# A change to a kernel

A Trainium2 kernel in raw Bass for eight cores. Each change is traced through the code before it is run; then its result is given, and at the end why.

## The inputs

From the reference program:

~~~python
kernel_name = 'mk_seq_preln_d1_jaxref_1024_7ed302'
def setup_inputs(seed: int = 0):
    np.random.seed(seed)
    _w = jnp.asarray
    def _L0_attn_setup():
        import jax, jax.numpy as jnp
        import numpy as np
        H = 16
        LN_EPS = 1e-05
        def _layernorm(x, g, b):
            mu = jnp.mean(x, axis=-1, keepdims=True)
            var = jnp.mean(jnp.square(x - mu), axis=-1, keepdims=True)
            return (x - mu) * jax.lax.rsqrt(var + LN_EPS) * g + b
        key = jax.random.key(seed)
        ks = jax.random.split(key, 4)
        B, T, D = (32, 1024, 1024)
        s = 1.0 / np.sqrt(D)
        return {'x': jax.random.normal(ks[0], (B, T, D), dtype=jnp.float32), 'ln_g': jnp.ones((D,), jnp.float32), 'ln_b': jnp.zeros((D,), jnp.float32), 'Wq': jax.random.normal(ks[1], (D, D), dtype=jnp.float32) * s, 'bq': jnp.zeros((D,), jnp.float32), 'Wk': jax.random.normal(ks[2], (D, D), dtype=jnp.float32) * s, 'bk': jnp.zeros((D,), jnp.float32), 'Wv': jax.random.normal(ks[3], (D, D), dtype=jnp.float32) * s, 'bv': jnp.zeros((D,), jnp.float32)}
    _L0_attn_in = _L0_attn_setup()
    def _L0_ffn_setup():
        import jax, jax.numpy as jnp
        import numpy as np
        DIM = 1024
        HIDDEN = 3072
        SCALE = 1.0 / 127.0
        def _dequant(w_int, dtype):
            return w_int.astype(dtype) * jnp.asarray(SCALE, dtype)
        key = jax.random.key(seed)
        k_x, k_g, k_u, k_d = jax.random.split(key, 4)
        x = jax.random.normal(k_x, (4, 2048, DIM), dtype=jnp.float32)
        w_gate = jax.random.randint(k_g, (HIDDEN, DIM), -127, 128, dtype=jnp.int32)
        w_up = jax.random.randint(k_u, (HIDDEN, DIM), -127, 128, dtype=jnp.int32)
        w_down = jax.random.randint(k_d, (DIM, HIDDEN), -127, 128, dtype=jnp.int32)
        return {'x': x, 'w_gate': w_gate, 'w_up': w_up, 'w_down': w_down}
    _L0_ffn_in = _L0_ffn_setup()
    _d = {
        "L0_attn_x": _L0_attn_in["x"],
        "L0_attn_ln_g": _L0_attn_in["ln_g"],
        "L0_attn_ln_b": _L0_attn_in["ln_b"],
        "L0_attn_Wq": _L0_attn_in["Wq"],
        "L0_attn_bq": _L0_attn_in["bq"],
        "L0_attn_Wk": _L0_attn_in["Wk"],
        "L0_attn_bk": _L0_attn_in["bk"],
        "L0_attn_Wv": _L0_attn_in["Wv"],
        "L0_attn_bv": _L0_attn_in["bv"],
        "L0_ffn_w_gate": _L0_ffn_in["w_gate"],
        "L0_ffn_w_up": _L0_ffn_in["w_up"],
        "L0_ffn_w_down": _L0_ffn_in["w_down"],
    }
    _x0 = _d["L0_attn_x"]
    _d["L0_attn_x"] = jax.random.normal(jax.random.fold_in(jax.random.key(seed), 1), (16, 2048, 1024), dtype=_x0.dtype)
    del _x0
    return _d
~~~

## The kernel

This version passes the check below. Parts that the changes do not touch are left out, as marked.

~~~python
import numpy as np
import concourse.bass as bass
import concourse.mybir as mybir
from concourse.bass_utils import run_bass_kernel_spmd
F32 = mybir.dt.float32
BF16 = mybir.dt.bfloat16
I32 = mybir.dt.int32
AF = mybir.ActivationFunctionType
AX = mybir.AxisListType
OP = mybir.AluOpType
NCORES = 8
T = 2048
D = 1024
HID = 3072
NSEQ = 2
TOK = NSEQ * T
NCH = TOK // 128
CPS = T // 128
NDT = D // 128
NHC = HID // 128
NBLK = TOK // 512
NPAIR = NHC // 2
NSB = TOK // 1024
# ... lines 24 to 30 stand in the diff
BSUM = {1: (11, 22, OP.add), 3: (12, 22, OP.subtract), 4: (21, 11, OP.subtract),
        6: (11, 12, OP.add), 7: (21, 22, OP.add)}
APLAIN = {3: 11, 4: 22}
BPLAIN = {2: 11, 5: 22}
APLACE = {1: 0, 2: 1, 5: 2, 6: 3, 7: 4, 3: 5, 4: 6}
BPLACE = {1: 0, 3: 1, 4: 2, 6: 3, 7: 4, 2: 5, 5: 6}
WBLOCK = {11: 5, 22: 6, 12: 7, 21: 8}
class Prog:
# ... lines 39 to 56 left out
    def op(self, eng, fn, *after, signal=True):
        if not signal:
            self.queue[eng].append((_flat(after), fn, None, 0))
            return None
        h, tok = self._bump(self.SIGNAL[eng], 1)
        self.queue[eng].append((_flat(after), fn, h, 1))
        return tok
    def dma(self, eng, sem, out, in_, *after):
        h, tok = self._bump("d_" + sem, 16)
        self.queue[eng].append((_flat(after), lambda e: e.dma_start(out=out, in_=in_), h, 16))
        return tok
# ... lines 68 to 85 left out
def _flat(tokens):
    out = []
    for t in tokens:
        if t is None:
            continue
        if not isinstance(t, tuple) or not isinstance(t[0], str):
            out.extend(_flat(t))
        else:
            out.append(t)
    return out
class Slots:
    def __init__(self, n):
        self.n = n
        self.free = [[] for _ in range(n)]
def build():
    nc = bass.Bass("TRN2", target_bir_lowering=False)
    def din(name, shape, dt=F32):
        return nc.dram_tensor(name, shape, dt, kind="ExternalInput").ap()
    def scratch(name, shape, dt):
        return nc.dram_tensor(name, shape, dt, kind="Internal").ap()
    x_in = din("x", [TOK, D])
    g_in = din("ln_g", [128, NDT])
    b_in = din("ln_b", [128, NDT])
    w_in = {w: din("W" + w, [NDT, 128, D]) for w in "qkv"}
    bq_in = din("bq", [128, NDT])
    bk_in = din("bk", [D])
    bv_in = din("bv", [D])
    wgu_in = din("wgu", [NPAIR, 2, 128, 4 * 512], I32)
    wd_in = din("wd", [NPAIR, 128, 4 * 512], I32)
    ident_in = din("ident", [128, 128])
    out_hbm = nc.dram_tensor("out", [TOK, D], F32, kind="ExternalOutput").ap()
    s_wgu = scratch("s_wgu", [NPAIR, 2, 128, 7 * 512], BF16)
# ... lines 118 to 124 stand in the diff
    s_m = scratch("s_m", [NSEQ, D], F32)
    arena = nc.alloc_sbuf_tensor("arena", [128, 207 * KB], mybir.dt.uint8)
    base = nc.lookup_mloc(arena).addr
    def A(name, shape, dt, kb):
        return nc.alloc_sbuf_tensor_at(name, shape, dt, offset=base + int(kb * KB)).ap()
    ident = A("ident_f", [128, 128], F32, 0)
    ones = A("ones", [128, 128], F32, 0.5)
    identb = A("ident_b", [128, 128], BF16, 1)
    st = A("st", [128, NCH, 12], F32, 1.25)
    st3 = A("st3", [128, NCH, 6], F32, 2.75)
# ... lines 135 to 144 left out
    x0 = A("x0", [128, 2, D], F32, 16.5)
    t0 = A("t0", [128, D], F32, 24.5)
    hl0 = A("hl0", [128, 2, D], BF16, 28.5)
    kst = A("kst", [128, 2, D], F32, 32.5)
    kmax = A("kmax", [128, NSEQ, D], F32, 40.5)
    ek = A("ek", [128, 2, D], F32, 32.5)
    vs = A("vs", [128, 2, D], F32, 40.5)
    esum = A("esum", [128, D], F32, 48.5)
    qc = A("qc", [128, 2, NDT, 128], F32, 24.5)
    rb = A("rb", [128, D], F32, 32.5)
    yt = A("yt", [128, D], F32, 36.5)
    ty = A("ty", [128, D], F32, 40.5)
    nb = A("nb", [128, 4, 512], F32, 44.5)
    nsum = A("nsum", [128, 2, 512], F32, 116.5)
    npr = A("npr", [128, 2, 2, 512], BF16, 120.5)
    wb = [A(f"wb{i}", [128, 9, 512], BF16, kb) for i, kb in enumerate((160.5, 169.5, 16.5))]
    wsl = [A(f"w{i}", [128, 2, NDT, D], BF16, 52.5 + 32 * i) for i in range(2)]
    stage = A("stage", [128, 2, D], F32, 116.5)
    acc = A("acc", [128, D], F32, 124.5)
    xt = A("xt", [128, 8, 2, NDT, 128], BF16, 128.5)
    x1 = A("x1", [128, 2, D], F32, 160.5)
    wkst = A("wkst", [128, NDT, D], F32, 84.5)
    t1 = A("t1", [128, D], F32, 168.5)
    hl1 = A("hl1", [128, 2, D], BF16, 172.5)
    bk_bc = A("bk_bc", [128, D], F32, 176.5)
    bv_bc = A("bv_bc", [128, D], F32, 180.5)
# ... lines 171 to 189 stand in the diff
    pbb = [pb[6 + v].bitcast(BF16) for v in range(2)]
    P = Prog(nc)
    pfree = [[] for _ in range(8)]
    turn = [0]
    def next_bank():
        i = turn[0] % 4
# ... lines 196 to 200 left out
    def group(pairs, *after, bank=None):
        i = next_bank() if bank is None else bank
        tok = None
        for n, (lhsT, rhs) in enumerate(pairs):
            last = n == len(pairs) - 1
            tok = mm(pb[i], lhsT, rhs, n == 0, last, *((list(after) + pfree[i]) if n == 0 else ()),
                     signal=last)
        return i, tok
    def dve(fn, *after):
        return P.op("vector", fn, *after)
    def act(fn, *after):
        return P.op("scalar", fn, *after)
    def pool(fn, *after):
        return P.op("gpsimd", fn, *after)
    xs = Slots(4)
    xtok = {}
    def load_x(c, i):
        xtok[c] = P.dma("sync", f"x{i}", xbuf(i), x_in[c * 128:(c + 1) * 128, :], xs.free[i])
    load_x(0, 0)
    c_id = P.dma("gpsimd", "c0", ident, ident_in[:, :])
    c_g = P.dma("scalar", "c1", g_col, g_in[:, :])
    c_b = P.dma("scalar", "c2", b_col, b_in[:, :])
# ... lines 223 to 225 left out
    def moments(src, dst, i, *after):
        a = dve(lambda e: e.bn_stats(out=bst[:, i, 0:6], in_=src[:, 0:512]), *after, bfree[i])
        b = dve(lambda e: e.bn_stats(out=bst[:, i, 6:12], in_=src[:, 512:1024]))
# ... lines 229 to 232 left out
    def stats(c, i):
# ... lines 234 to 236 left out
        v = dve(lambda e: e.tensor_scalar(out=s[:, 3:4], in0=s[:, 1:2], scalar1=1.0 + EPS,
                                          scalar2=EPS * EPS, op0=OP.mult, op1=OP.add))
        r = act(lambda e: e.activation(out=s[:, 4:6], in_=s[:, 2:4], func=AF.Sqrt), v)
        q = dve(lambda e: e.reciprocal(out=s[:, 6:8], in_=s[:, 4:6]), r)
        n = dve(lambda e: e.tensor_scalar(out=s[:, 8:10], in0=s[:, 6:8], scalar1=s[:, 0:1],
                                          scalar2=-1.0, op0=OP.mult, op1=OP.mult), q)
        o = dve(lambda e: e.tensor_scalar_add(out=s[:, 10:11], in0=s[:, 6:7], scalar1=1.0))
        return n, o
    tbuf = (t0, t1)
    hlbuf = (hl0, hl1)
    tfree = [[], []]
    hlfree = [[], []]
    def normal(src, scale, shift, j, *after):
# ... lines 250 to 257 stand in the diff
        hl = hlbuf[j]
        out = []
        for v in range(2):
            for k in range(NDT):
                tok = P.op("tensor", lambda e, v=v, k=k: e.transpose(
                    pbb[v][:, k * 128:(k + 1) * 128], hl[:, v, k * 128:(k + 1) * 128], identb),
                    *((ready, c_idb, pfree[6 + v]) if k == 0 else ()), signal=k == NDT - 1)
            flat = dst[:, v].rearrange("p a b -> p (a b)")
            if v == 0:
                m = act(lambda e, flat=flat, v=v: e.copy(flat, pbb[v]), tok, *after)
            else:
                m = dve(lambda e, flat=flat, v=v: e.tensor_copy(out=flat, in_=pbb[v]), tok, *after)
            pfree[6 + v] = [m]
            out.append(m)
        hlfree[j] = [tok]
        return out
    stg = Slots(2)
# ... lines 275 to 277 left out
    def weight_pair(w, slot, k, buf, ld):
        hi = act(lambda e: e.activation(out=wsl[slot][:, 0, k, :], in_=buf, func=AF.Copy,
                                        scale=g_col[:, k:k + 1]), ld, c_g, wfree[slot])
        lo = dve(lambda e: e.scalar_tensor_tensor(out=wsl[slot][:, 1, k, :], in0=buf,
                                                  scalar=g_col[:, k:k + 1], in1=wsl[slot][:, 0, k, :],
                                                  op0=OP.mult, op1=OP.subtract), hi)
        wtok[w].append(lo)
# ... lines 285 to 300 left out
        stg.free[i] = [wtok[w][-1]]
    wsum = {}
    wtok = {w: [] for w in "qkv"}
    def bias_row(w, dst, src, banks=(None, None)):
# ... lines 305 to 324 left out
        pfree[i] = [m]
        accfree = [tok]
        return m
    def project(w, slot, tile, h, *after, bank=None):
        hs = slice(h * 512, (h + 1) * 512)
        pairs = []
        for k in range(NDT):
            for a, b in ((0, 0), (0, 1), (1, 0)):
                pairs.append((tile[:, a, k, :], wsl[slot][:, b, k, hs]))
        return group(pairs, wtok[w][-1], *after, bank=bank)
    wbs = Slots(3)
# ... lines 336 to 339 left out
    NPIECE = 3 * NPAIR
    def piece_load(n):
        i = n % 3
        src = wgu_in[n // 2, n % 2] if n < 2 * NPAIR else wd_in[n - 2 * NPAIR]
        wbl[n] = P.dma("gpsimd", f"wb{i}", wb[i][:, 5:9, :].rearrange("p a b -> p (a b)"), src, wbs.free[i])
    def piece_sum(n):
        buf = wb[n % 3]
        sums, place = (ASUM, APLACE) if n < 2 * NPAIR else (BSUM, BPLACE)
        wbsum[n] = [dve(lambda e, m=m, a=a, b=b, op=op: e.tensor_tensor(
            out=buf[:, place[m], :], in0=buf[:, WBLOCK[a], :], in1=buf[:, WBLOCK[b], :], op=op),
            wbl[n], wbs.free[n % 3]) for m, (a, b, op) in sums.items()]
    def piece_store(n):
        i = n % 3
        if n < 2 * NPAIR:
            t = P.dma("sync", f"wbs{i}", s_wgu[n // 2, n % 2], wb[i][:, 0:7, :].rearrange("p a b -> p (a b)"),
                      wbsum[n])
            wgu_st[n] = t
        else:
            t = P.dma("sync", f"wbs{i}", s_wd[:, :, n - 2 * NPAIR, :].transpose([1, 0, 2]), wb[i][:, 0:7, :],
# ... lines 359 to 371 stand in the diff
    c_bk = None
    def prep_a(c):
        sready[c] = stats(c, c % 4)
    def prep_b(c):
        s = st[:, c, :]
        a, nready[c] = normal(xbuf(c % 4), s[:, 7:8], s[:, 9:10], c % 2, sready[c][0])
        xs.free[c % 4] = [a]
    def prep_c(c):
        i = c % 8
        xready[c] = turned(c % 2, nready[c], xt[:, i], xts.free[i])
        xstore[c] = P.dma("gpsimd", f"xst{i}", s_xT[c],
                          xt[:, i].rearrange("p v a b -> p (v a b)"), xready[c])
    def max_done(s):
        out = []
        for h in range(2):
            i = next_bank()
            for j in range(4):
                k = 4 * h + j
                tok = P.op("tensor", lambda e, i=i, j=j, k=k: e.transpose(
                    pb[i][:, j * 128:(j + 1) * 128], kmax[:, s, k * 128:(k + 1) * 128], ident),
                    *((kmtok[s], c_id, pfree[i]) if j == 0 else ()), signal=j == 3)
            m = dve(lambda e, i=i, h=h: e.tensor_reduce(
                out=mcol[:, s, 4 * h:4 * h + 4], in_=pb[i].rearrange("p (a b) -> p a b", b=128),
                axis=AX.X, op=OP.max), tok)
            pfree[i] = [m]
            out.append(m)
        i = next_bank()
        tr = P.op("tensor", lambda e, i=i: e.transpose(pb[i][0:NDT, 0:128], mcol[:, s, :], ident),
                  out, pfree[i])
        m = dve(lambda e, i=i: e.tensor_copy(out=mrow[:, s, :], in_=pb[i][0:NDT, 0:128]), tr)
        pfree[i] = [m]
        d = P.dma("sync", f"mst{s}", s_m[s].rearrange("(k p) -> k p", p=128), mrow[:, s, :], m)
# ... lines 404 to 446 left out
    for c in range(NCH):
        s, i = divmod(c, CPS)[0], c % 8
        if c + 4 < NCH:
            load_x(c + 4, c % 4)
        if 1 <= c and c + 2 < NCH:
# ... lines 452 to 454 left out
        for h in range(2):
            hs = slice(h * 512, (h + 1) * 512)
            pi, tok = early[c][h] if c in early else project("k", 0, xt[:, i], h, xready[c])
            m = dve(lambda e, pi=pi, hs=hs, c=c: e.tensor_add(
                out=kst[:, c % 2, hs], in0=pb[pi], in1=bk_bc[:, hs]), tok, c_bk, kfree[c % 2])
            pfree[pi] = [m]
            ev.append(m)
            if h == 0 and 2 <= c and c + 1 < NCH:
                prep_c(c + 1)
        xts.free[i] = [tok, xstore[c]]
# ... lines 465 to 470 left out
                out=kmax[:, s, :], in0=kmax[:, s, :], in1=kst[:, c % 2, :]), ev, kmtok[s])
        kstore[c] = P.dma("gpsimd", f"kst{c % 2}", s_k[c * 128:(c + 1) * 128, :], kst[:, c % 2, :], ev)
        kfree[c % 2] = [kstore[c], kmtok[s]]
        if 2 <= c < 2 + NDT:
            weight_tile("v", 1, c - 2)
        if c == 2 + NDT:
# ... lines 477 to 488 stand in the diff
    estok = None
# ... lines 490 to 502 stand in the diff
        a = dve(lambda e: e.tensor_sub(out=kl[:, i, :], in0=kl[:, i, :], in1=m_bc[:, s, :]),
                klk[c], mbc[s])
        b = act(lambda e: e.activation(out=ek[:, j, :], in_=kl[:, i, :], func=AF.Exp), a, ekfree[j])
        kls.free[i] = [b]
        if c % CPS == 0:
# ... lines 508 to 511 left out
    def attend(c):
        s, j = c // CPS, c % 2
        b0 = 4 + 2 * s
        for p in range(NDT):
            tok = mm(pb[b0 + p // 4][:, (p % 4) * 128:(p % 4 + 1) * 128],
                     ek[:, j, p * 128:(p + 1) * 128], vs[:, j, p * 128:(p + 1) * 128],
                     c % CPS == 0 and p % 4 == 0, c % CPS == CPS - 1,
                     *((ekready[c][0], vready[c], pfree[b0], pfree[b0 + 1]) if p == 0 else ()),
# ... lines 520 to 525 left out
    def sums_done(s):
        nonlocal esfree
        i = next_bank()
        for p in range(NDT):
            tok = mm(pb[i][:, p:p + 1], esum[:, p * 128:(p + 1) * 128], ones[:, 0:1], True, True,
                     *((estok, c_ones, pfree[i]) if p == 0 else ()), signal=p == NDT - 1)
        esfree = [tok]
        r = dve(lambda e: e.reciprocal(out=rk[:, s, :], in_=pb[i][:, 0:NDT]), tok)
        pfree[i] = [r]
        rkready[s] = r
    def attend_done(s, last):
# ... lines 537 to 539 left out
        for n in range(2):
            for q in range(2):
                ps = slice(64 * q, 64 * q + 64)
                m = dve(lambda e, n=n, q=q, ps=ps: e.tensor_tensor(
                    out=att[ps, s, 4 * n:4 * n + 4, 64 * q:64 * q + 64],
                    in0=pb[b0 + n][ps, :].rearrange("p (a b) -> p a b", b=128)[:, :, 64 * q:64 * q + 64],
                    in1=rk[ps, s, 4 * n:4 * n + 4].unsqueeze(2).to_broadcast([64, 4, 64]),
                    op=OP.mult), r, last, c_att)
# ... lines 548 to 557 stand in the diff
        wbs.free[i] = kend
    piece_load(0)
    c_bq = None
    for c in range(NCH):
        i = c % 8
        if c + 4 < NCH:
            load_xt(32 + c + 4, c + 4)
        if c + 2 < NCH:
            load_k(c + 2)
        ev = []
        for h in range(2):
            hs = slice(h * 512, (h + 1) * 512)
            pi, tok = project("v", 1, xt[:, i], h, xready[c])
            m = dve(lambda e, pi=pi, hs=hs, c=c: e.tensor_add(
                out=vs[:, c % 2, hs], in0=pb[pi], in1=bv_bc[:, hs]), tok, c_bv, vfree[c % 2])
            pfree[pi] = [m]
            ev.append(m)
            if h == 0 and c > 0:
                attend(c - 1)
            if h == 0 and (c + 1) % CPS == 0:
                sums_done(c // CPS)
            if h == 0 and c + 1 < NCH:
# ... lines 580 to 585 stand in the diff
            c_bq = bias_col("q")
        for n in range(max(c, 2 * c - 28), max(c + 1, 2 * c - 26)):
            if n + 1 < NPIECE:
                piece_load(n + 1)
            piece_sum(n)
# ... lines 591 to 593 left out
    attend(NCH - 1)
    vlast = tok
    klast3 = list(kls.free[0]) + list(kls.free[1]) + list(kls.free[2])
    vend = [vlast, vready[NCH - 1], klast3]
    qstore = {}
    hstore = {}
    qcs = Slots(2)
# ... lines 601 to 604 left out
    nbfree = []
    rbtok = {}
    yparts = {}
    yorder = [8 * b + 4 * h + j for b in range(NSB) for j in range(4) for h in range(2)]
    ystart = [attready[1], ekready[NCH - 1][1], vend, wbs.free]
    ysl = {c: n % 2 for n, c in enumerate(yorder)}
    nstore = {}
    nbtok = {}
    nsfree = [[ystart], [ystart]]
# ... lines 614 to 619 stand in the diff
        xtok[c] = P.dma("sync", f"x{i}", x0[:, i, :], x_in[c * 128:(c + 1) * 128, :], xs.free[i], extra)
        qcl[c] = P.dma("sync", f"qc{i}", qc[:, i], s_qT[:, :, c * 128:(c + 1) * 128].transpose([1, 0, 2]),
                       [qstore[(k, c // 4)] for k in range(NDT)], qcs.free[i], extra)
    def y_base(c):
        nonlocal rbfree
        i = ysl[c]
        rbtok[c] = act(lambda e: e.activation(out=rb, in_=x0[:, i, :], func=AF.Identity,
                                              bias=st[:, c, 8:9], scale=st[:, c, 10:11]),
                       xtok[c], sready[c], rbfree, ystart if c == yorder[0] else [])
        xs.free[i] = [rbtok[c]]
        yparts[c] = []
    def y_part(c, n):
# ... lines 632 to 636 left out
        for j, p in enumerate(heads):
            tok = mm(pb[b][:, j * 130:(j + 1) * 130], qc[:, i, p, :], att[:, s, p, :], j == 0, True,
                     *((qcl[c], attready[s], pfree[b]) if j == 0 else ()), signal=j == m_ - 1)
        r = rq[:, n % 2, 0:2 * m_]
        src = pb[b][:, 0:130 * m_].rearrange("p (a b) -> p a b", b=130)
        a = dve(lambda e: e.reciprocal(out=r.rearrange("p (a b) -> p a b", b=2), in_=src[:, :, 128:130]), tok)
        m = dve(lambda e: e.tensor_tensor(
            out=yt[:, 384 * n:384 * n + 128 * m_].rearrange("p (a l) -> p a l", l=64),
            in0=src[:, :, 0:128].rearrange("p a (h l) -> p a h l", l=64),
            in1=r.rearrange("p (a b) -> p a b", b=2).unsqueeze(3).to_broadcast([128, m_, 2, 64]),
            op=OP.mult), a, ytfree)
        pfree[b] = [m]
        yparts[c].append(m)
# ... lines 650 to 657 left out
    def y_var(c):
        s = st3[:, c, :]
        g = moments(rb, s, ysl[c], ytok[c])
        ytok[c] = dve(lambda e: e.tensor_scalar_add(out=s[:, 2:3], in0=s[:, 1:2], scalar1=EPS), g)
    def y_root(c):
        s = st3[:, c, :]
        hstore[c] = P.dma("sync", "hst", s_h[c * 128:(c + 1) * 128, :], rb, ytok[c])
        ytok[c] = act(lambda e: e.activation(out=s[:, 3:4], in_=s[:, 2:3], func=AF.Sqrt), ytok[c])
    def y_scale(c):
        s = st3[:, c, :]
        q = dve(lambda e: e.reciprocal(out=s[:, 4:5], in_=s[:, 3:4]), ytok[c])
        ytok[c] = dve(lambda e: e.tensor_scalar(out=s[:, 5:6], in0=s[:, 4:5], scalar1=s[:, 0:1],
                                                scalar2=-1.0, op0=OP.mult, op1=OP.mult), q)
    def y_norm(c):
# ... lines 672 to 676 left out
        rbfree = [a, hstore[c]]
    def y_turn(c):
        nonlocal tyfree
        toks = []
        for h in range(2):
            for k in range(4):
                tok = P.op("tensor", lambda e, h=h, k=k: e.transpose(
                    pb[6 + h][:, k * 128:(k + 1) * 128], ty[:, (4 * h + k) * 128:(4 * h + k + 1) * 128], ident),
                    *((ytok[c], c_id, pfree[6 + h]) if k == 0 else ()), signal=k == 3)
            toks.append(tok)
        tyfree = [tok]
        ytok[c] = toks
    def y_blocks(c):
        half = c % 8 // 4
        for h in range(2):
            m = act(lambda e, h=h: e.copy(nb[:, 2 * half + h, :], pb[6 + h]), ytok[c][h], nbfree)
            pfree[6 + h] = [m]
            nbtok[(half, h)] = m
# ... lines 695 to 712 stand in the diff
            if m in BSUM:
                x, y, op = BSUM[m]
                src = nsum[:, i, :]
                ready = dve(lambda e: e.tensor_tensor(out=src, in0=nb[:, nblock[x], :],
# ... lines 717 to 724 stand in the diff
            g = 8 * b + n
            nxt = yorder[g + 1] if g + 1 < NCH else None
            def begin(c=c, nxt=nxt):
                if nxt is not None:
                    y_fetch(nxt)
                y_part(c, 0)
            def norm(c=c, nxt=nxt):
                y_norm(c)
# ... lines 733 to 742 stand in the diff
            self.steps, self.calls, self.done, self.turn = steps, calls, 0, 0
        def __call__(self):
            self.turn += 1
            upto = min(len(self.steps), len(self.steps) * self.turn // self.calls)
            while self.done < upto:
                self.steps[self.done]()
                self.done += 1
    rfree = [[vend], [vend], [], []]
    rld = {}
    def load_ring(n):
        i = n % 4
# ... lines 754 to 770 stand in the diff
        if b == 2:
            y_fetch(yorder[0])
            y_base(yorder[0])
            fill = Steps(y_steps(0), 44)
        s0 = 4 * (b % 2)
        for k in range(NDT):
            es = slice(k * 128, (k + 1) * 128)
            pairs = []
            for d in range(NDT):
                for a, v in ((0, 0), (0, 1), (1, 0)):
                    pairs.append((wsl[0][:, a, d, es], xt[:, s0:s0 + 4, v, d, :]))
            pi, tok = group(pairs, wtok["q"][-1], [xready[4 * b + j] for j in range(4)])
            i = nq % 3
            nq += 1
            m = act(lambda e, pi=pi, i=i, k=k: e.activation(out=qs[:, i, :], in_=pb[pi], func=AF.Exp,
                                                            bias=bq_col[:, k:k + 1]), tok, c_bq, qfree[i])
            pfree[pi] = [m]
            qstore[(k, b)] = P.dma("gpsimd", f"qst{i}", s_qT[k, :, b * 512:(b + 1) * 512], qs[:, i, :], m)
            qfree[i] = [qstore[(k, b)]]
            if fill:
                fill()
        for j in range(4):
            xts.free[s0 + j] = [tok]
        if b + 2 < NBLK:
            load_q_block(b + 2)
# ... lines 796 to 801 stand in the diff
        load_nx(0, n)
    load_ring(2)
# ... lines 804 to 813 stand in the diff
        for m in SEQ:
            r = BANK[m]
            first = r not in bank
            if first:
                bank[r] = bank6[0] % 6
                bank6[0] += 1
            i = bank[r]
            pairs = pairs_of(m)
            for n, (lhsT, rhs) in enumerate(pairs):
                last = n == len(pairs) - 1
                t = mm(pb[i], lhsT, rhs, first and n == 0, last,
                       *((after_of(m), pfree[i] if first else kept[r]) if n == 0 else ()), signal=last)
            tok[m] = t
            if m == 3:
                kept[r] = act(lambda e, i=i: e.copy(s3, pb[i]), t, free)
            elif m == 2:
                kept[r] = act(lambda e, i=i: e.copy(s2, pb[i]), t, free)
                diff = pool(lambda e: e.tensor_sub(out=s3, in0=s3, in1=s2), kept["P"], kept["Q"])
            elif m == 1:
                kept[r] = act(lambda e, i=i: e.copy(s1, pb[i]), t, free)
# ... lines 834 to 839 stand in the diff
                b = dve(lambda e, j=bank["P"]: e.tensor_sub(out=s2, in0=s2, in1=pb[j]), a, tok[5], p_read)
                pfree[bank["P"]] = [p_read, b]
                pfree[i] = [q_read, a]
            elif m == 7:
# ... lines 844 to 928 stand in the diff
                              *after)
                return gtok[q]
            def gated(q, t, src):
                htok[q] = dve(lambda e: e.scalar_tensor_tensor(
                    out=hf[:, q, :], in0=src, scalar=QS, in1=gt[q], op0=OP.mult, op1=OP.mult),
                    t, gtok[q], hffree[q])
                gtfree[q] = [htok[q]]
# ... lines 936 to 990 stand in the diff
        last = []
        def write(q, t, src, j=j):
# ... lines 993 to 1019 stand in the diff
    with nc.Block() as block:
        P.emit(block)
    return nc
_NC_CACHE = {}
def kernel(**inputs):
# ... lines 1025 to 1032 left out
    def cols(v):
        return np.ascontiguousarray(v.reshape(NDT, 128).T)
    def wt(name):
        return np.ascontiguousarray(arr(name).T).reshape(NDT, 128, D)
    def blocks(w):
        w = w.reshape(2, NPAIR, 128, 2, 4, 128).transpose(0, 3, 1, 5, 4, 2)
        return np.stack([w[0, 0], w[1, 1], w[0, 1], w[1, 0]], axis=2)
    gu = np.stack([blocks(arr("L0_ffn_w_gate", np.int32)), blocks(arr("L0_ffn_w_up", np.int32))], axis=1)
    wd = arr("L0_ffn_w_down", np.int32).T.reshape(2, NPAIR, 128, 2, 512)
# ... lines 1042 to 1063 left out
~~~

## The check

Each version is built for the chip and then run in the instruction-level simulator with its race detector on. The run must end, and the outputs must be finite and agree with the reference within bounds. A version can fail by a data race, a semaphore race, a deadlock, NaN or inf, wrong values, a read of memory that it has not written, or a refusal by the build. The simulator fills memory that was never written with NaN and refuses most reads of bytes that still belong to an earlier tile.

## Change 1, to the kernel above

~~~diff
--- before.py
+++ after.py
@@ -24,7 +24,7 @@
 EPS = 1e-5
 QS = 1.0 / 127.0
 KB = 1024
-SEQ = (3, 2, 1, 5, 4, 7, 6)
+SEQ = (3, 2, 6, 1, 5, 4, 7)
 BANK = {3: "P", 2: "Q", 1: "R", 5: "P", 4: "Q", 7: "R", 6: "T"}
 ASUM = {1: (11, 22, OP.add), 2: (21, 22, OP.add), 5: (11, 12, OP.add),
         6: (21, 11, OP.subtract), 7: (12, 22, OP.subtract)}
@@ -118,7 +118,7 @@
     s_wd = scratch("s_wd", [7, 128, NPAIR, 512], BF16)
     s_xT = scratch("s_xT", [NCH, 128, 2 * D], BF16)
     s_n = scratch("s_n", [NSB, 7, 4, 128, D], BF16)
-    s_g = scratch("s_g", [NCH // 2, 7, 128, NPAIR, 256], BF16)
+    s_g = scratch("s_g", [NCH // 2, 4, 128, NPAIR, 128], F32)
     s_k = scratch("s_k", [TOK, D], F32)
     s_qT = scratch("s_qT", [NDT, 128, TOK], F32)
     s_h = scratch("s_h", [TOK, D], F32)
@@ -171,19 +171,20 @@
     m_bc = A("m_bc", [128, NSEQ, D], F32, 184.5)
     kl = A("kl", [128, 3, D], F32, 192.5)
     qs = A("qs", [128, 3, 512], F32, 192.5)
-    nx = [A(f"nx{i}", [128, 4, 2, 4, 128], BF16, 160.5 + 8 * i if i < 4 else 84.5 + 8 * (i - 4))
-          for i in range(7)]
+    nx = [A(f"nx{i}", [128, 4, 2, 4, 128], BF16, kb) for i, kb in
+          enumerate((160.5, 168.5, 176.5, 184.5, 84.5, 92.5, 100.5, 66.5, 74.5, 128.5))]
     ring = [A(f"ring{i}", [128, 7, 4, 128], BF16, kb) for i, kb in enumerate((108.5, 198.5, 52.5, 59.5))]
-    hf = A("hf", [128, 9, 512], F32, 66.5)
-    ho = A("ho", [128, 7, 4, 2, 128], BF16, 128.5)
-    ps = A("ps", [128, 2, 3, 512], F32, 142.5)
-    gt = [A(f"gt{i}", [128, 512], F32, kb) for i, kb in enumerate((124.5, 126.5, 154.5, 156.5))]
+    hf = A("hf", [128, 4, 512], F32, 136.5)
+    ps = A("ps", [128, 2, 3, 512], F32, 144.5)
+    gt = [A(f"gt{i}", [128, 512], F32, kb) for i, kb in enumerate((124.5, 126.5, 156.5, 158.5))]
+    hb = A("hb", [128, 4, NPAIR, 128], F32, 16.5)
+    hsum = [A(f"hsum{i}", [128, NPAIR, 128], F32, kb) for i, kb in enumerate((192.5, 160.5))]
+    hring = [A(f"hr{i}", [128, NPAIR, 2, 128], BF16, kb)
+             for i, kb in enumerate((8, 116.5, 128.5, 74.5, 198.5, 108.5, 66.5))]
     wdn = [A(f"wdn{i}", [128, NPAIR, 512], BF16, kb)
-           for i, kb in enumerate((16.5, 28.5, 40.5, 160.5, 172.5, 84.5, 96.5))]
-    hring = [A(f"hr{i}", [128, NPAIR, 2, 128], BF16, kb)
-             for i, kb in enumerate((108.5, 198.5, 116.5, 52.5, 58.5, 64.5, 70.5))]
-    h1 = [A(f"h1{i}", [128, 2, D], F32, kb) for i, kb in enumerate((184.5, 76.5))]
-    ost = A("ost", [128, 4, 512], F32, 128.5)
+           for i, kb in enumerate((40.5, 168.5, 180.5, 84.5, 96.5, 52.5, 136.5))]
+    h1 = [A(f"h1{i}", [128, D], F32, kb) for i, kb in enumerate((80.5, 124.5))]
+    ost = [A(f"ost{i}", [128, 512], F32, kb) for i, kb in enumerate((134.5, 166.5, 156.5, 158.5))]
     def xbuf(i):
         return x0[:, i, :] if i < 2 else x1[:, i - 2, :]
     pb = [nc.alloc_psum_tensor(f"pb{i}", [128, 512], F32).ap() for i in range(8)]
@@ -250,8 +251,8 @@
         t, hl = tbuf[j], hlbuf[j]
         a = act(lambda e: e.activation(out=t, in_=src, func=AF.Identity, bias=shift, scale=scale),
                 *after, tfree[j])
-        b = dve(lambda e: e.tensor_copy(out=hl[:, 0], in_=t), a, hlfree[j])
-        d = dve(lambda e: e.tensor_sub(out=hl[:, 1], in0=t, in1=hl[:, 0]), b)
+        b = act(lambda e: e.copy(hl[:, 0], t), a, hlfree[j])
+        d = dve(lambda e: e.tensor_sub(out=hl[:, 1], in0=t, in1=hl[:, 0]), b, hlfree[j])
         tfree[j] = [d]
         return a, d
     def turned(j, ready, dst, *after):
@@ -359,13 +360,22 @@
                       wbsum[n])
             wd_st[n - 2 * NPAIR] = t
         wbs.free[i] = [t]
-    sready = {}
-    nready = {}
     xts = Slots(8)
     xstore = {}
     xready = {}
+    kls = Slots(3)
+    klk = {}
+    kstore = {}
+    def load_k(c):
+        i = c % 3
+        klk[c] = P.dma("sync", f"kl{i}", kl[:, i, :], s_k[c * 128:(c + 1) * 128, :], kstore[c], kls.free[i])
+    def load_xt(n, c):
+        i = n % 8
+        xready[c] = [P.dma("sync", f"xl{i}", xt[:, i].rearrange("p v a b -> p (v a b)"), s_xT[c],
+                           xstore[c], xts.free[i])]
+    sready = {}
+    nready = {}
     kfree = [[], []]
-    kstore = {}
     mready = {}
     mbc = {}
     kmtok = {}
@@ -477,12 +487,12 @@
             c_bv = bias_row("v", bv_bc, bv_in)
         if c == CPS + 1:
             max_done(0)
+        if c >= NCH - 4:
+            load_xt(32 + c - NCH + 4, c - NCH + 4)
+    load_k(0)
+    load_k(1)
     max_done(1)
     wfree[0] = [klast]
-    kls = Slots(3)
-    for i in range(3):
-        kls.free[i] = []
-    klk = {}
     ekfree = [[kstore[NCH - 2], kstore[NCH - 1]], [kstore[NCH - 2], kstore[NCH - 1]]]
     vfree = [[mready[0], mready[1]], [mready[0], mready[1]]]
     esfree = []
@@ -490,13 +500,6 @@
     ekready = {}
     vready = {}
     attready = {}
-    def load_k(c):
-        i = c % 3
-        klk[c] = P.dma("sync", f"kl{i}", kl[:, i, :], s_k[c * 128:(c + 1) * 128, :], kstore[c], kls.free[i])
-    def load_xt(n, c):
-        i = n % 8
-        xready[c] = [P.dma("sync", f"xl{i}", xt[:, i].rearrange("p v a b -> p (v a b)"), s_xT[c],
-                           xstore[c], xts.free[i])]
     def exps(c):
         nonlocal estok, esfree
         s, i, j = c // CPS, c % 3, c % 2
@@ -548,10 +551,6 @@
                 out.append(m)
             pfree[b0 + n] = [out[-2], out[-1]]
         attready[s] = out
-    for c in range(4):
-        load_xt(32 + c, c)
-    for c in range(2):
-        load_k(c)
     exps(0)
     kend = [klast, kfree[0], kfree[1], tfree, hlfree, ev, xs.free]
     for i in range(3):
@@ -580,6 +579,8 @@
                 exps(c + 1)
         vready[c] = ev
         xts.free[i] = [tok]
+        if c >= NCH - 4:
+            load_xt(64 + c - NCH + 4, c - NCH + 4)
         if 1 <= c <= NDT:
             weight_tile("q", 0, c - 1)
         if c == NDT + 1:
@@ -614,6 +615,7 @@
     npfree = [[ystart], [ystart]]
     nmade = {}
     nlow = {}
+    nhigh = {}
     def y_fetch(c):
         i = ysl[c]
         extra = ystart if c in yorder[:2] else []
@@ -695,18 +697,21 @@
     nblock = {11: 0, 21: 1, 12: 2, 22: 3}
     def y_product(b, j, n):
         nonlocal nbfree
-        if n > 1:
+        if n > 2:
+            nstore[(b, n - 3, j)] = P.dma("sync", f"npr{(n - 3) % 2}", s_n[b, n - 3, j],
+                                          npr[:, (n - 3) % 2].rearrange("p v t -> p (v t)"), nlow[n - 3])
+            npfree[(n - 3) % 2] = [nstore[(b, n - 3, j)]]
+        if 1 < n < 9:
             k = n - 2
-            nstore[(b, k, j)] = P.dma("sync", f"npr{k % 2}", s_n[b, k, j],
-                                      npr[:, k % 2].rearrange("p v t -> p (v t)"), nlow[k])
-            npfree[k % 2] = [nstore[(b, k, j)]]
+            whole, ready = nmade[k]
+            nlow[k] = dve(lambda e: e.tensor_sub(out=npr[:, k % 2, 1, :], in0=whole, in1=npr[:, k % 2, 0, :]),
+                          nhigh[k], ready, npfree[k % 2])
+            nsfree[k % 2] = [nlow[k], nhigh[k]]
+            nbfree = [nlow[k], nhigh[k]]
         if 0 < n < 8:
-            k = n - 1
-            whole, hi, ready = nmade[k]
-            nlow[k] = dve(lambda e: e.tensor_sub(out=npr[:, k % 2, 1, :], in0=whole, in1=npr[:, k % 2, 0, :]),
-                          hi, ready, npfree[k % 2])
-            nsfree[k % 2] = [nlow[k], hi]
-            nbfree = [nlow[k], hi]
+            h = (n - 1) % 2
+            part, made = nmade[n - 1]
+            nhigh[n - 1] = act(lambda e: e.copy(npr[:, h, 0, :], part), made, npfree[h])
         if n < 7:
             m, i = SEQ[n], n % 2
             ready = list(nbtok.values())
@@ -717,8 +722,7 @@
                                                       in1=nb[:, nblock[y], :], op=op), ready, nsfree[i])
             else:
                 src = nb[:, nblock[BPLAIN[m]], :]
-            hi = act(lambda e: e.copy(npr[:, i, 0, :], src), ready, npfree[i])
-            nmade[n] = (src, hi, ready)
+            nmade[n] = (src, ready)
     def y_steps(b):
         out = []
         for n, c in enumerate(yorder[8 * b:8 * b + 8]):
@@ -733,10 +737,10 @@
                 if nxt is not None:
                     y_base(nxt)
             out += [begin, lambda c=c: y_part(c, 1), lambda c=c: y_part(c, 2), lambda c=c: y_sum(c),
-                    lambda c=c: y_var(c), lambda c=c: y_root(c), lambda c=c: y_scale(c), norm,
+                    lambda: None, lambda c=c: y_var(c), lambda c=c: y_root(c), lambda c=c: y_scale(c), norm,
                     lambda c=c: y_turn(c), lambda c=c: y_blocks(c)]
             if n % 2 == 1:
-                out += [lambda j=n // 2, m=m: y_product(b, j, m) for m in range(9)]
+                out += [lambda j=n // 2, m=m: y_product(b, j, m) for m in range(10)]
         return out
     class Steps:
         def __init__(self, steps, calls):
@@ -754,17 +758,17 @@
         k = n % (2 * NPAIR)
         rld[n] = P.dma("sync", f"ring{i}", ring[i].rearrange("p m a b -> p (m a b)"), s_wgu[k // 2, k % 2],
                        wgu_st[k], rfree[i])
-    nxfree = [[vend, wbs.free] for _ in range(7)]
+    nxfree = [[vend, wbs.free] for _ in range(7)] + [[], [], []]
     nxld = {}
     def load_nx(b, n):
-        nxld[(b, n)] = P.dma("sync", f"nx{n}", nx[n].rearrange("p j v a t -> p j (v a t)"),
-                             s_n[b, n].transpose([1, 0, 2]), [nstore[(b, n, j)] for j in range(4)], nxfree[n])
+        i = (7 * b + n) % 10
+        nxld[(b, n)] = P.dma("sync", f"nx{i}", nx[i].rearrange("p j v a t -> p j (v a t)"),
+                             s_n[b, n].transpose([1, 0, 2]), [nstore[(b, n, j)] for j in range(4)], nxfree[i])
     qfree = [[klast3] for _ in range(3)]
     nq = 0
     def load_q_block(b):
         for j in range(4):
             load_xt(64 + 4 * b + j, 4 * b + j)
-    load_q_block(0)
     load_q_block(1)
     fill = None
     for b in range(NBLK):
@@ -796,6 +800,8 @@
     qlast = tok
     rfree[2] = [qlast]
     rfree[3] = [qlast]
+    for i in range(7, 10):
+        nxfree[i] = [qlast]
     load_ring(0)
     load_ring(1)
     for n in range(7):
@@ -804,10 +810,7 @@
     load_ring(3)
     bank6 = [0]
     psfree = [[qlast, qfree], [qlast, qfree]]
-    nset = [0]
-    def strassen(pairs_of, after_of, use12, use21, use11, use22, step):
-        k = nset[0] % 2
-        nset[0] += 1
+    def strassen(k, pairs_of, after_of, use12, use21, use11, use22, step):
         s3, s2, s1 = ps[:, k, 0, :], ps[:, k, 1, :], ps[:, k, 2, :]
         free = psfree[k]
         bank, tok, kept = {}, {}, {}
@@ -834,6 +837,9 @@
                 both = pool(lambda e: e.tensor_add(out=s1, in0=s1, in1=s3), kept["R"], diff)
             elif m == 5:
                 p_read = use12(i, t)
+                c = dve(lambda e, i=bank["T"]: e.tensor_add(out=s1, in0=pb[i], in1=s1), tok[6], both)
+                pfree[bank["T"]] = [c]
+                u22 = use22(s1, c)
             elif m == 4:
                 a = dve(lambda e, i=i: e.tensor_add(out=s2, in0=pb[i], in1=s3), t, diff)
                 q_read = use21(i, [t, a])
@@ -844,85 +850,81 @@
                 c = dve(lambda e, i=i: e.tensor_add(out=s2, in0=pb[i], in1=s2), t, b)
                 pfree[i] = [c]
                 u11 = use11(s2, c)
-            else:
-                c = dve(lambda e, i=i: e.tensor_add(out=s1, in0=pb[i], in1=s1), t, both)
-                pfree[i] = [c]
-                u22 = use22(s1, c)
             step(m, t)
         psfree[k] = [u11, u22, a, both]
     hblock = {11: 0, 12: 1, 21: 2, 22: 3}
-    def hidden_sums(b, p, htok):
-        made, low = {}, {}
-        reads = {q: [] for q in range(4)}
-        def total(k):
-            m = SEQ[k]
-            if m in ASUM:
-                x, y, op = ASUM[m]
-                x, y = hblock[x], hblock[y]
-                q = 4 + list(ASUM).index(m)
-                ready = pool(lambda e: e.tensor_tensor(out=hf[:, q, :], in0=hf[:, x, :], in1=hf[:, y, :],
-                                                       op=op), htok[x], htok[y], hffree[q])
-                reads[x].append(ready)
-                reads[y].append(ready)
-            else:
-                q = hblock[APLAIN[m]]
-                ready = htok[q]
-            made[k] = (q, hf[:, q, :].rearrange("p (j t) -> p j t", t=128), ready)
-        def high(k):
-            q, src, ready = made[k]
-            low[k] = act(lambda e: e.copy(ho[:, k, :, 0, :], src), ready, hofree[k])
-        def rest(k):
-            q, src, ready = made[k]
-            lo = dve(lambda e: e.tensor_sub(out=ho[:, k, :, 1, :], in0=src, in1=ho[:, k, :, 0, :]),
-                     low[k], ready, hofree[k])
-            low[k] = lo
-            if q >= 4:
-                hffree[q] = [lo]
-            else:
-                reads[q].append(lo)
-                hffree[q] = reads[q]
-        def store(k):
-            gstore[(b, p, k)] = P.dma("sync", f"ho{k}", s_g[4 * b:4 * b + 4, k, :, p, :].transpose([1, 0, 2]),
-                                      ho[:, k].rearrange("p j v t -> p j (v t)"), low[k])
-            hofree[k] = [gstore[(b, p, k)]]
-        def step(i):
-            for k, f in ((i - 3, store), (i - 2, rest), (i - 1, high), (i, total)):
-                if 0 <= k < 7:
-                    f(k)
-            if i == 9:
-                for q in range(4):
-                    hffree[q] = reads[q]
-        return [lambda: None] + [lambda i=i: step(i) for i in range(10)]
     pending = []
-    hffree = [[] for _ in range(9)]
-    hofree = [[] for _ in range(7)]
+    hffree = [[] for _ in range(4)]
     gtfree = [[qfree], [qfree], [qfree], [qfree]]
     gstore = {}
     lastmm = [None]
+    def store_hidden(b, p, q, tok):
+        gstore[(b, q)] = P.dma("sync", f"hf{q}", s_g[4 * b:4 * b + 4, q, :, p, :].transpose([1, 0, 2]),
+                               hf[:, q, :].rearrange("p (j t) -> p j t", t=128), tok)
+        hffree[q] = [gstore[(b, q)]]
     wdl = {}
-    hld = {}
+    hbl = {}
+    hbfree = [[] for _ in range(4)]
+    hsfree = [[], []]
     hrfree = [[] for _ in range(7)]
+    hready = {}
+    hmade = {}
+    NHS = 7 * (NCH // 2)
+    hlast = {11: 4, 21: 2, 12: 6, 22: 6}
     def load_down(n, *after):
         wdl[n] = P.dma("sync", f"wdn{n}", wdn[n].rearrange("p a b -> p (a b)"),
                        s_wd[BPLACE[SEQ[n]]].rearrange("p a b -> p (a b)"), list(wd_st.values()), *after)
-    def load_hr(n):
+    def load_hb(j, x):
+        q = hblock[x]
+        hbl[(j, x)] = P.dma("sync", f"hb{q}", hb[:, q].rearrange("p a t -> p (a t)"),
+                            s_g[j, q].rearrange("p a t -> p (a t)"), gstore[(j // 4, q)], hbfree[q])
+    def hidden_total(n):
         j, k = divmod(n, 7)
-        hld[n] = P.dma("sync", f"hr{n % 7}", hring[n % 7].rearrange("p a v t -> p (a v t)"),
-                       s_g[j, k].rearrange("p a b -> p (a b)"),
-                       [gstore[(j // 4, p, k)] for p in range(NPAIR)], hrfree[n % 7])
+        m = SEQ[k]
+        if m in ASUM:
+            x, y, op = ASUM[m]
+            src = hsum[n % 2]
+            ready = dve(lambda e: e.tensor_tensor(out=src, in0=hb[:, hblock[x]], in1=hb[:, hblock[y]], op=op),
+                        hbl[(j, x)], hbl[(j, y)], hsfree[n % 2])
+            used = (x, y)
+        else:
+            x = APLAIN[m]
+            src = hb[:, hblock[x]]
+            ready = hbl[(j, x)]
+            used = (x,)
+        hi = act(lambda e: e.copy(hring[n % 7][:, :, 0, :], src), ready, hrfree[n % 7])
+        hmade[n] = (src, ready, hi, used)
+    def hidden_rest(n):
+        j, k = divmod(n, 7)
+        src, ready, hi, used = hmade[n]
+        lo = dve(lambda e: e.tensor_sub(out=hring[n % 7][:, :, 1, :], in0=src, in1=hring[n % 7][:, :, 0, :]),
+                 hi, ready, hrfree[n % 7])
+        hready[n] = lo
+        if SEQ[k] in ASUM:
+            hsfree[n % 2] = [lo]
+        for x in hblock:
+            if x in used:
+                hbfree[hblock[x]] = [lo, ready, hi]
+            if hlast[x] == k and j + 1 < NCH // 2:
+                load_hb(j + 1, x)
     for b in range(NSB):
         fill = Steps(y_steps(b + 1), 150) if b + 1 < NSB else None
         if b == NSB - 1:
             yend = [nsfree, npfree, nbfree, tyfree, ytfree, rbfree, qcs.free, xs.free]
-            for n in range(3):
-                load_down(n, yend)
-            hrfree[2] = yend
+            for q in range(4):
+                hbfree[q] = yend
+            for i, x in ((0, None), (1, None), (2, 9), (3, 8)):
+                hrfree[i] = [yend, [] if x is None else nxfree[x]]
+            hsfree = [[qfree], nxfree[0]]
+            for x in hblock:
+                load_hb(0, x)
+            load_down(0, yend)
         for p in range(NPAIR):
             n = (b * NPAIR + p) * 2
             gtok = {}
             htok = {}
             def operands(n):
-                return lambda m: [(ring[n % 4][:, APLACE[m], k, :], nx[SEQ.index(m)][:, :, v, k, :])
+                return lambda m, b=b: [(ring[n % 4][:, APLACE[m], k, :], nx[(7 * b + SEQ.index(m)) % 10][:, :, v, k, :])
                                   for k in range(4) for v in range(2)]
             def silu(q, t, src, *after):
                 gtok[q] = act(lambda e: e.activation(out=gt[q], in_=src, func=AF.Silu, scale=QS), t, gtfree[q],
@@ -936,55 +938,54 @@
                 return htok[q]
             def step(m, t):
                 lastmm[0] = t
-                if pending:
+                while pending and m != 7:
                     pending.pop(0)()
                 if fill:
                     fill()
+                k = SEQ.index(m)
                 if p == NPAIR - 1 and step.u == 1:
-                    nxfree[SEQ.index(m)] = [t]
-                    if b + 1 < NSB:
-                        load_nx(b + 1, SEQ.index(m))
+                    nxfree[(7 * b + k) % 10] = [t]
+                    if 3 <= k + 3 < 7 and b + 1 < NSB:
+                        load_nx(b + 1, k + 3)
+                    if b == NSB - 1 and k in (1, 2, 4, 5):
+                        load_down({1: 1, 2: 2, 4: 3, 5: 4}[k], nxfree[(7 * b + k - 1) % 10],
+                                  nxfree[(7 * b + k) % 10])
+                if p == NPAIR - 2 and step.u == 1 and k < 3 and b + 1 < NSB:
+                    load_nx(b + 1, k)
+                if b == NSB - 1 and step.u == 1 and p >= NPAIR - 5 and k in (2, 5):
+                    n = p - (NPAIR - 5)
+                    if n == 4:
+                        hrfree[4] = rfree[1]
+                    (hidden_total if k == 2 else hidden_rest)(n)
             for u, use in enumerate((silu, gated)):
                 step.u = u
-                strassen(operands(n + u), lambda m, n=n + u: (rld[n], nxld[(b, SEQ.index(m))]),
+                strassen(u, operands(n + u), lambda m, n=n + u: (rld[n], nxld[(b, SEQ.index(m))]),
                          lambda i, t: use(2, t, pb[i]), lambda i, t: use(1, t, pb[i]),
                          lambda src, t: use(0, t, src), lambda src, t: use(3, t, src), step)
                 rfree[(n + u) % 4] = [lastmm[0]]
                 if n + u + 4 < 2 * NPAIR * NSB:
                     load_ring(n + u + 4)
-            pending.extend(hidden_sums(b, p, htok))
+            for q in (2, 3, 1, 0):
+                pending.append(lambda b=b, p=p, q=q, tok=htok[q]: store_hidden(b, p, q, tok))
     while pending:
         pending.pop(0)()
-    hend = [lastmm[0], hffree, hofree, gtfree, psfree]
-    hrfree[0] = [rfree[0]]
-    hrfree[1] = [rfree[1]]
-    for i in range(3, 7):
-        hrfree[i] = hend
-    h1s = Slots(2)
-    h1s.free = [hend, hend]
+    hend = [lastmm[0], hffree, gtfree, psfree]
+    hrfree[5] = [rfree[0]]
+    hrfree[6] = [nxfree[7]]
+    h1free = [[hend, nxfree[8]], [hend]]
     h1ld = {}
-    ofree = [hend, hend, hend, hend]
+    ofree = [hend, [hend, nxfree[0]], hend, hend]
     outs = []
     def load_h1(j):
-        i = j % 2
         for h in range(2):
             c = 8 * (j // 4) + 4 * h + j % 4
-            h1ld[(j, h)] = P.dma("sync", f"h1{i}{h}", h1[i][:, h, :], s_h[c * 128:(c + 1) * 128, :],
-                                 hstore[c], h1s.free[i])
-    for n in range(3):
-        load_hr(n)
-    load_down(3, hend)
-    load_hr(3)
-    load_down(4, hend)
-    load_hr(4)
+            h1ld[(j, h)] = P.dma("sync", f"h1{h}", h1[h], s_h[c * 128:(c + 1) * 128, :], hstore[c], h1free[h])
     load_down(5, hend)
-    load_hr(5)
     load_down(6, hend)
-    load_hr(6)
     load_h1(0)
-    load_h1(1)
+    hidden_total(5)
     def store_out(q, c, ws, m):
-        o = P.dma("sync", f"out{q}", out_hbm[c * 128:(c + 1) * 128, ws], ost[:, q, :], m)
+        o = P.dma("sync", f"out{q}", out_hbm[c * 128:(c + 1) * 128, ws], ost[q], m)
         ofree[q] = [o]
         outs.append(o)
     for j in range(NCH // 2):
@@ -993,27 +994,29 @@
             h, w = q // 2, q % 2
             c = 8 * (j // 4) + 4 * h + j % 4
             ws = slice(w * 512, (w + 1) * 512)
-            m = dve(lambda e: e.scalar_tensor_tensor(out=ost[:, q, :], in0=src, scalar=QS,
-                                                     in1=h1[j % 2][:, h, ws], op0=OP.mult, op1=OP.add),
-                    t, h1ld[(j, h)], ofree[q])
+            m = dve(lambda e: e.scalar_tensor_tensor(out=ost[q], in0=src, scalar=QS, in1=h1[h][:, ws],
+                                                     op0=OP.mult, op1=OP.add), t, h1ld[(j, h)], ofree[q])
             pending.append(lambda: store_out(q, c, ws, m))
             last.append(m)
             return m
         def step(m, t, j=j):
             n = 7 * j + SEQ.index(m)
             hrfree[n % 7] = [t]
-            if n + 7 < 7 * (NCH // 2):
-                load_hr(n + 7)
-            while pending and m in (3, 7, 6):
+            while pending and m in (3, 4):
                 pending.pop(0)()
-        strassen(lambda m, j=j: [(hring[SEQ.index(m)][:, p, v, :], wdn[SEQ.index(m)][:, p, :])
-                                 for p in range(NPAIR) for v in range(2)],
-                 lambda m, j=j: (hld[7 * j + SEQ.index(m)], wdl[SEQ.index(m)]),
+            if n + 6 < NHS:
+                hidden_total(n + 6)
+            if n + 5 < NHS:
+                hidden_rest(n + 5)
+        strassen(1, lambda m, j=j: [(hring[SEQ.index(m)][:, p, v, :], wdn[SEQ.index(m)][:, p, :])
+                                    for p in range(NPAIR) for v in range(2)],
+                 lambda m, j=j: (hready[7 * j + SEQ.index(m)], wdl[SEQ.index(m)]),
                  lambda i, t: write(1, t, pb[i]), lambda i, t: write(2, t, pb[i]),
                  lambda src, t: write(0, t, src), lambda src, t: write(3, t, src), step)
-        h1s.free[j % 2] = last
-        if j + 2 < NCH // 2:
-            load_h1(j + 2)
+        for h in range(2):
+            h1free[h] = last
+        if j + 1 < NCH // 2:
+            load_h1(j + 1)
     while pending:
         pending.pop(0)()
     P.op("sync", lambda e: e.nop(), outs, signal=False)
~~~

### Trace

1. The diff, in order.
   - `SEQ` becomes (3, 2, 6, 1, 5, 4, 7).
   - `s_g` becomes [16, 4, 128, 12, 128] F32.
   - New addresses: `nx` (10 slots), `hf`, `ps`, `gt`, `hb`, `hsum`, `hring`, `wdn`, `h1`, `ost`.
   - `normal`: the high-half copy moves to ScalarE.
   - `load_k` and `load_xt` are defined earlier; the first loads of the V and Q phases are issued earlier.
   - `y_product` is staggered over 10 calls; `y_steps` gains one empty step.
   - `load_nx` uses slot (7b+n)%10.
   - `strassen` takes `k`, and product 6 is consumed at m=5.
   - `hidden_sums` is replaced by `store_hidden`, `load_hb`, `hidden_total`, `hidden_rest`.
   - `h1` and output staging change.

2. `normal`. `b` on ScalarE waits for `a` and `hlfree[j]`; `d` waits for `b`. `tfree[j] = [d]` thus covers both readers of `t`, and `d` waits for the transposes that read `hl`. Closed.

3. Early xt loads. At c=28, `load_xt(32, 0)` writes slot 0. Its last K user is chunk 24, with `xts.free[0] = [tok, xstore[24]]`. c=31 loads chunk 3 into slot 3, after chunk 27. `prep_c(29)` to `prep_c(31)` use slots 5 to 7. In the V loop, c=28 issues n=64 into slot 0, last read by chunk 24. `xready[0..3]` is overwritten only after its V use. `load_q_block(0)` wanted exactly n=64..67. Closed.
   `load_k(0)` and `load_k(1)` wait for `kstore`. `kl` is 192.5 to 204.5, above `m_bc`, which ends at 192.5. No printed K-phase buffer lies there.

4. `y_product`. For product k: made at call k, high at k+1, low at k+2, store at k+3. Can high k overwrite `npr[k%2]` too early? At n=k+1 the store of k-2 is issued first and sets `npfree` for that same parity. `nsum[n%2]` waits for `nsfree`, set by low n-2 in the same call. Calls n=8 and n=9 finish low 6 and store 6. Each call has its own scope, and the local variables its lambdas use (`whole`, `k`, `part`, `h`, `src`, `x`, `y`, `op`) are not reassigned. `nbfree` names only the last pair, but the tokens count up per engine and the Trainium skill calls the ScalarE and VectorE queues strict FIFO; `nlow[6]` also waits for `nhigh[6]`. Closed.

5. Are the steps issued before `load_nx` needs `nstore`? One block has 8·11 + 4·10 = 128 steps. At p=10, u=1, k=0 the fill has been called 10·14+7+1 = 148 times: 128·148//150 = 126 steps. Missing are calls 8 and 9 of the last j, which store products 5 and 6. `load_nx(b+1, 0)` needs product 0, stored at call 3. At k=2 the count reaches 150 and everything is issued; products 3 to 6 load at p=11. In the first fill, 48 calls exceed 44. No missing key.

6. nx slots. b=0 uses 0..6, b=1 uses 7,8,9,0..3, b=2 uses 4..9,0, b=3 uses 1..7. Early loads take 7b+7..7b+9, free since the block before (b=0: `[qlast]`). At p=11, `load_nx(b+1, k+3)` takes slot (7b+k)%10, whose `nxfree` was set one line earlier. Bytes: nx7 66.5–74.5 and nx8 74.5–82.5 lie in `wsl[0]`, nx9 128.5–136.5 in `xt[:, 0:2]`; all were last read by `qlast`. `operands` binds `b` as a default. Closed.

7. `strassen`. Banks for set 0 are P0 Q1 T2 R3, for set 1 P4 Q5 T0 R1. T0 waits for `pfree[0] = [p_read, b]` of set 0. Product 6 enters none of the m branches at its own turn. At m=5, `tok[6]` and `both` both exist, since m=1 precedes 5; `c` adds T into `s1`, frees T, and `u22` reads `s1`. Is R, still open for m=7, disturbed? m=7 accumulates into bank R after `kept["R"]`; T is another bank, so its `first_mm` clears nothing of R. The Trainium skill limits that clearing to the one 2 KiB bank. At m=5 the VectorE read is of T and `use12` reads P, so no bank is shared. The pool operations touch only `ps`. `psfree` gets `u11, u22, a, both`, covering s1, s2 and s3. Closed.

8. `hf` and `s_g`. `pending` from pair p is emptied at m=3 of pair p+1, before its `gated` calls read `hffree[q]`. `gstore[(b, q)]` keeps only the last p, but store p+1 waits for `htok`, which waited for store p. So the kept token implies all twelve, and semaphore `hf{q}` never has two stores in flight. `load_hb(0, x)` at b=3 finds `gstore[(0, q)]`, set by b=1; block 3 is needed only from j=12, after the drain. Both sides of the store are [128, 4, 128] F32.

9. Hidden operand addresses, in KiB.
   - `hb` 16.5–40.5 covers x0, qc, rb, yt; `wdn0` 40.5–52.5 covers ty, nb: `yend`.
   - hr1 116.5 covers nsum and npr: `yend`. hr2 is in nx9, hr3 in nx8: those `nxfree`.
   - hsum1 is in nx0, idle in b=3: `nxfree[0]`. hsum0 is over qs: `qfree`.
   - hr4 198.5–204.5 is in ring1. Last n with n%4=1 is 93, finished at p=10; `hrfree[4] = rfree[1]` is taken at p=11, and `load_ring(97)` is refused.
   - hr5 is in ring0 (n=92): `rfree[0]`. hr6 is in nx7: `nxfree[7]`.
   - wdn1 to wdn4 lie over nx1/2, nx2/3, nx4/5, nx5/6; k = 1, 2, 4, 5 pass exactly those tokens.
   - wdn5 covers ring2/3, wdn6 covers hf and ps set 0: `hend`. Down uses only set 1, at 150.5–156.5, above wdn6's end 148.5.
   - h1 and ost sit over nx8, gt, nx9 and nx0, each behind `hend`.
   hr0 at 8–14 overlays buffers whose lines are left out.

10. Hidden loop. n=0..4 run at p=7..11 with `hidden_total` at k=2 and `hidden_rest` at k=5, so `hready[0..4]` exist before down starts; `hidden_total(5)` follows. Down step n does total n+6, then rest n+5. First trip: total 6 uses the initial `hrfree[6]`, rest 5. Next: total 7 reuses ring 0 behind `hrfree[0] = [t]`, set by step 0. Last: the `NHS` = 112 guards stop total at n=105 and rest at n=106.
    Block reads by k: 11; 21,22; 21,11; 11,22; 11,12; 22; 12,22. Last uses are 11:4, 21:2, 12:6, 22:6, matching `hlast`. Could a total need an `hbl` not yet issued? Total (j+1, k=0) comes before rest (j, k=6) but needs only 11, loaded at rest k=4. Total k=1 needs 22, issued one step earlier. Could a reload overtake a reader? `hi` of k=5 reads block 22 directly, but its `lo` waits for it and precedes lo 6 on VectorE. Closed.

11. Outputs. At m=4 the stores of q=1, 3, 2 are popped, at the next m=3 that of q=0; each `ofree[q]` is set before its next write. `h1free` holds all four writes before `load_h1(j+1)`.

12. Every wait names a token already issued, so queue order gives no cycle. The high-low split keeps its arithmetic. The highest printed new range ends at 205.5 of 207 KiB. The riskiest new access is the write of hr4 over ring1 while the last pair still multiplies; `hrfree[4] = rfree[1]` closes it. hr0 at 8 KiB rests on unseen addresses, guarded by `yend`. The forecast is a pass.

Verdict before the run: it passes the check (chance of passing: 84 in 100).

### Result

The version passed the check. It also gave the right result on a Trainium2 chip.

## Why change 1 passed

A near version failed with a data race:

~~~text
RaceCondition: Single-core race (core 0)
READ(npr_72) without proper synchronization with prior op WRITE(npr_72) which is Activation instruction #224, but this READ is only synchronized with Activation instructions through #223.
Prior Instruction I-9100 : ACT TensorCopy out=[dt.bfloat16@npr_72_set+1024:[[2048, 128], [1, 512]]] in=[dt.float32@nb_70_set:[[2048, 128], [1, 512]]]  update:S[ac]++1
Current Instruction I-4905 : DVE TensorTensor out=[dt.bfloat16@npr_72_set+1536:[[2048, 128], [1, 512]]] in=[dt.float32@nsum_71_set:[[1024, 128], [1, 512]], dt.bfloat16@npr_72_set+1024:[[2048, 128], [1, 512]]] op=AluOpType.subtract  update:S[dv]++1
~~~

From that version to this one (the hunks that bear on the fault; 5 others are left out):

~~~diff
--- before.py
+++ after.py
@@ -711,7 +710,7 @@
             nbfree = [nlow[k], nhigh[k]]
         if 0 < n < 8:
-            k = n - 1
-            part, made = nmade[k]
-            nhigh[k] = act(lambda e: e.copy(npr[:, k % 2, 0, :], part), made, npfree[k % 2])
+            h = (n - 1) % 2
+            part, made = nmade[n - 1]
+            nhigh[n - 1] = act(lambda e: e.copy(npr[:, h, 0, :], part), made, npfree[h])
         if n < 7:
             m, i = SEQ[n], n % 2
~~~

The easiest place to break it is `y_product`. `op` puts `fn` on a queue and the body runs at emission, so a lambda reads its variables' final values, while its wait tokens are fixed when it is queued.

The near version queued `nlow[k]` with `k = n - 2` and then ran `k = n - 1` in the same call. The queued subtraction used the later `k`, so it addressed the other `npr` slot while waiting only for its own product's high half.

The message shows this. The DVE subtraction takes `nsum_71_set` at offset 0, which holds a product of even sequence index. Yet it reads `npr_72_set+1024` and writes `+1536`, the high and low halves of slot 1. Activation #224 writes that slot from `nb_70_set`, block 11, which `BPLAIN` gives to product 2, sequence index 1. The read is covered only through #223.

The passing version keeps `k` for the low half alone and uses `h = (n - 1) % 2` for the high half, so each body and its wait name one slot. The deciding rule, late binding in a closure, comes from the code; the message confirms the pair.

The trace in hindsight. The forecast was right. Step 4 decided it: it checked that the lambdas' variables "are not reassigned", which is exactly what the near version broke.

Step 6 is false in "all were last read by `qlast`": `xt[:, 0:2]`, under nx9, is last read at b=6, since b=7 has `s0` = 4. `qlast` still covers it in TensorE order.

Step 7 is false in "Banks for set 0 are P0 Q1 T2 R3" beyond the first call: the third call, again set 0, gets P2 Q3 T4 R5.

Step 12 is false in "The highest printed new range ends at 205.5": that is the end of ring1, which the diff leaves unchanged. The highest new range is hr4, which ends at 204.5 KiB.

Step 9's hr0 at 8 KiB rested on left-out addresses; the simulator run, with its race detector on, settles that doubt for this version.

To carry over. When a pipelined helper queues several lambdas in one call, check that no variable used in an already queued body, and not bound there as a default, is assigned again before the call returns, because the wait keeps the old value and the body takes the new one.
